# A change to a kernel

A Trainium2 kernel in Tile for eight cores. Each change is traced through the code before it is run; then its result is given, and at the end why.

## The inputs

From the reference program:

~~~python
kernel_name = 'mk_early_fusion_d1_tok_img1024_r4_8daf4b'
~~~

The reference program's inputs, by name, type and shape, before any split over the cores:

~~~text
x: bfloat16 [32, 3, 96, 96]
txt: bfloat16 [32, 32, 256]
L0_tok_ln1_g: bfloat16 [768]
L0_tok_ln1_b: bfloat16 [768]
L0_tok_W_proj: bfloat16 [768, 256]
L0_tok_b_proj: bfloat16 [256]
L0_tok_ln2_g: bfloat16 [256]
L0_tok_ln2_b: bfloat16 [256]
L0_tok_cls_token: bfloat16 [1, 1, 256]
L0_tok_pos_emb: bfloat16 [1, 37, 256]
L0_attn_q_w: bfloat16 [16, 64, 256]
L0_attn_q_b: bfloat16 [16, 1, 64]
L0_attn_k_w: bfloat16 [16, 64, 256]
L0_attn_k_b: bfloat16 [16, 1, 64]
L0_attn_v_w: bfloat16 [16, 64, 256]
L0_attn_v_b: bfloat16 [16, 1, 64]
L0_attn_l_w: bfloat16 [256, 1024]
L0_attn_l_b: bfloat16 [1, 256]
L0_ffn_w_g: bfloat16 [256, 8]
L0_ffn_c_fc: bfloat16 [8, 256, 1024]
L0_ffn_c_proj: bfloat16 [8, 1024, 256]
~~~

## The kernel

This version passes the check below.

~~~python
from contextlib import ExitStack
from concourse import bass, mybir
BF = mybir.dt.bfloat16
F32 = mybir.dt.float32
U32 = mybir.dt.uint32
ACT = mybir.ActivationFunctionType
ALU = mybir.AluOpType
AX = mybir.AxisListType
PSUM = bass.MemoryType.PSUM
D = 256
NI = 4
S = 69
H = 16
E = 8
C = 128
CAP = 690
EPS = 1e-5
GROUPS = [list(range(8))]
P = 128
T = 3
R = 92
def input_shard_spec():
    ax = ("core_a", "core_b", "hbm")
    return {"x": (ax, None, None, None), "txt": (ax, None, None)}
def kernel(tc, ins, outs):
    with ExitStack() as ctx:
        _body(tc, tc.nc, {k: t[:] for k, t in ins.items()}, outs[0][:], ctx)
def _body(tc, nc, ins, out, ctx):
    pid = nc.gpsimd.partition_id()
    cst = ctx.enter_context(tc.tile_pool(name="cst", bufs=1))
    wk = ctx.enter_context(tc.tile_pool(name="wk", bufs=3))
    ms = ctx.enter_context(ExitStack())
    pas = ctx.enter_context(ExitStack())
    pa = pas.enter_context(tc.tile_pool(name="pa", bufs=1))
    psA = ctx.enter_context(ExitStack())
    mm = psA.enter_context(tc.tile_pool(name="mm", bufs=2, space=PSUM))
    sgp = psA.enter_context(tc.tile_pool(name="sgp", bufs=3, space=PSUM))
    dmp = psA.enter_context(tc.tile_pool(name="dmp", bufs=1, space=PSUM))
    dmy = dmp.tile([P, 512], F32, name="dmy")
    def pair(shape=(P, 2, 512), dt=F32):
        return mm.tile(list(shape), dt, name="pp", tag="pp")
    def bank(shape=(P, 512), dt=F32):
        return sgp.tile(list(shape), dt, name="sg", tag="sg")
    ms.enter_context(tc.manual_schedule())
    sync, act, vec, pool, pe_ = nc.sync, nc.scalar, nc.vector, nc.gpsimd, nc.tensor
    xv = ins["x"].rearrange("b c (h p) v -> c b h (p v)", p=16)
    xs = pa.tile([72, 1536], BF, name="xs")
    for c, eng in enumerate((sync, act, pool)):
        eng.dma_start(out=xs[c * 24:(c + 1) * 24, :], in_=xv[c])
    wp = pa.tile([P, 2, 3, D], BF, name="wp")
    sync.dma_start(out=wp[:], in_=ins["L0_tok_W_proj"].rearrange("(a q c) e -> q a (c e)", a=2, c=3))
    g1 = pa.tile([P, 2, 3], BF, name="g1")
    b1 = pa.tile([P, 2, 3], BF, name="b1")
    act.dma_start(out=g1[:], in_=ins["L0_tok_ln1_g"].rearrange("(a q c) -> q a c", a=2, c=3))
    act.dma_start(out=b1[:], in_=ins["L0_tok_ln1_b"].rearrange("(a q c) -> q a c", a=2, c=3))
    act.preload_act_table_set("natural_log_exp_and_others")
    ones = cst.tile([P, P], BF, name="ones")
    vec.memset(ones[:], 1.0)
    zr = cst.tile([P, 512], BF, name="zr")
    vec.memset(zr[:], 0.0)
    ident = cst.tile([P, P], BF, name="ident")
    pool.memset(ident[:], 1.0)
    pool.affine_select(out=ident[:], in_=ident[:], pattern=[[-1, P]], compare_op=ALU.is_equal, fill=0.0, base=0, channel_multiplier=1)
    def warm(n):
        for _ in range(n):
            pe_.matmul(dmy[:], lhsT=ones[:], rhs=zr[:], start=True, stop=True)
    tr = pa.tile([66, 2, D], BF, name="tr")
    ta = pa.tile([66, 2, D], BF, name="ta")
    tv = ins["txt"].rearrange("(g a) j d -> a j g d", a=2)
    vec.memset(ta[:], 0.0)
    for a in range(2):
        sync.dma_start(out=tr[a * 33:a * 33 + 32], in_=tv[a])
        pool.dma_start(out=tr[a * 33 + 32:a * 33 + 33], in_=ins["L0_tok_cls_token"][0].unsqueeze(1).broadcast_to([1, 2, D]))
    for a in range(2):
        pool.dma_start(out=ta[a * 33 + 32:a * 33 + 33], in_=ins["L0_tok_pos_emb"][0, 0:1, :].unsqueeze(1).broadcast_to([1, 2, D]))
    pos = pa.tile([72, D], BF, name="pos")
    for a in range(2):
        pool.dma_start(out=pos[a * 36:(a + 1) * 36, :], in_=ins["L0_tok_pos_emb"][0, 1:37, :])
    def bload(name, src, p, n, eng):
        t = pa.tile([p, n], BF, name=name)
        eng.dma_start(out=t[:], in_=src.partition_broadcast(p))
        return t
    bp = pa.tile([1, D], BF, name="bp")
    act.dma_start(out=bp[:], in_=ins["L0_tok_b_proj"].unsqueeze(0))
    g2 = bload("g2", ins["L0_tok_ln2_g"], 72, D, act)
    b2 = bload("b2", ins["L0_tok_ln2_b"], 72, D, act)
    lb = bload("lb", ins["L0_attn_l_b"].rearrange("o d -> (o d)"), 72, D, sync)
    wqkv = []
    def wload(nm):
        t = pa.tile([P, 8, D], BF, name=f"w{nm}")
        sync.dma_start(out=t[:], in_=ins[f"L0_attn_{nm}_w"].rearrange("h p d -> (h p) d").rearrange("(m r) d -> r m d", r=P))
        wqkv.append(t)
    wload("q")
    wload("k")
    qb = pa.tile([P, 8], BF, name="qb")
    kb = pa.tile([P, 8], BF, name="kb")
    sync.dma_start(out=qb[:], in_=ins["L0_attn_q_b"].rearrange("(m a) o p -> (a o p) m", a=2))
    sync.dma_start(out=kb[:], in_=ins["L0_attn_k_b"].rearrange("(m a) o p -> (a o p) m", a=2))
    wload("v")
    vb = bload("vb", ins["L0_attn_v_b"].rearrange("h o p -> (h o p)"), P, 1024, sync)
    wl = pa.tile([P, 2, 1024], BF, name="wl")
    sync.dma_start(out=wl[:], in_=ins["L0_attn_l_w"].rearrange("(a r) f -> r a f", r=P))
    wg = cst.tile([P, 2, E], BF, name="wg")
    sync.dma_start(out=wg[:], in_=ins["L0_ffn_w_g"].rearrange("(k p) e -> p k e", p=P))
    w1 = []
    w2 = []
    def eload(e):
        a = cst.tile([P, 2, 1024], BF, name=f"w1_{e}")
        b = cst.tile([P, 8, D], BF, name=f"w2_{e}")
        sync.dma_start(out=a[:], in_=ins["L0_ffn_c_fc"][e].rearrange("(k p) f -> p k f", p=P))
        sync.dma_start(out=b[:], in_=ins["L0_ffn_c_proj"][e].rearrange("(f p) d -> p f d", p=P))
        w1.append(a)
        w2.append(b)
    def rsqrt(dst, var, eps=EPS):
        act.activation(out=dst, in_=var, func=ACT.Ln, bias=eps)
        act.activation(out=dst, in_=dst, func=ACT.Exp, scale=-0.5)
    xT = pa.tile([P, 2, NI, 96], BF, name="xT")
    kT = pa.tile([P, 8, NI, 96], BF, name="kT")
    vec.memset(xT[:, :, :, S:96], 0.0)
    vec.memset(kT[:, :, :, S:96], 0.0)
    warm(7)
    xp = pa.tile([P, 2, 3, NI, 36], BF, name="xp")
    xq = pa.tile([P, 2, 3, NI, 36], BF, name="xq")
    xr = [pa.tile([72, 6, 8, 16], BF, name=f"xr{a}") for a in range(2)]
    wpg = pa.tile([P, 2, 3, D + 2], BF, name="wpg")
    g1f = pa.tile([P, 2, 3], F32, name="g1f")
    bb = pa.tile([P, 6, 72], BF, name="bb")
    pool.memset(wpg[:, :, :, D:D + 1], 1.0)
    pool.tensor_copy(out=g1f[:], in_=g1[:])
    pool.tensor_copy(out=bb[:], in_=b1[:].rearrange("p a c -> p (a c)").unsqueeze(2).broadcast_to([P, 6, 72]))
    def wscale(j, eng):
        a, c = divmod(j, 3)
        if eng is act:
            act.mul(out=wpg[:, a, c, 0:D], in_=wp[:, a, c, :], mul=g1f[:, a, c:c + 1])
        else:
            eng.tensor_scalar(out=wpg[:, a, c, 0:D], in0=wp[:, a, c, :], scalar1=g1f[:, a, c:c + 1], scalar2=None, op0=ALU.mult)
    psx = [bank((P, 1024), BF) for a in range(2)]
    for a in range(2):
        vec.tensor_copy(out=xr[a][:], in_=xs[:, a * 768:(a + 1) * 768].rearrange("p (y w q) -> p w y q", y=8, w=6))
        for w in range(6):
            pe_.transpose(psx[a][:, w * 72:(w + 1) * 72], xr[a][:, w].rearrange("p y q -> p (y q)"), ident[:72, :72])
    for a in range(2):
        pv = psx[a][:, 0:432].rearrange("p (w z h) -> p z h w", h=6, z=12)
        vec.tensor_copy(out=xp[:, a].rearrange("p c b (h w) -> p (c b) h w", w=6), in_=pv)
    for j, eng in enumerate((vec, vec, vec, vec, act, act)):
        wscale(j, eng)
    for a in range(2):
        act.activation(out=xq[:, a], in_=xp[:, a], func=ACT.Square)
    h = [pa.tile([72, D], F32, name=f"h{j}") for j in range(4)]
    tps, sps = bank(), bank()
    zp = pair()
    zb = [zp[:, 0], zp[:, 1]]
    cols = lambda t, j, g: t[:, j // 3, j % 3, 2 * g:2 * g + 2, :].rearrange("p b s -> p (b s)")
    for j in range(6):
        pe_.matmul(tps[:72, 0:D], lhsT=bb[:, j, :], rhs=wp[:, j // 3, j % 3, :], start=(j == 0), stop=False)
    pe_.matmul(tps[:72, 0:D], lhsT=ones[0:1, :72], rhs=bp[:], start=False, stop=True)
    for j in range(6):
        pe_.matmul(sps[:72, 0:D], lhsT=ones[:, :72], rhs=wpg[:, j // 3, j % 3, 0:D], start=(j == 0), stop=(j == 5))
    sT = pa.tile([72, 2, D], F32, name="sT")
    act.copy(out=sT[:, 0, :], in_=sps[:72, 0:D])
    act.copy(out=sT[:, 1, :], in_=tps[:72, 0:D])
    for g in range(2):
        for j in range(6):
            pe_.matmul(zb[g][:72, 0:D + 1], lhsT=cols(xp, j, g), rhs=wpg[:, j // 3, j % 3, 0:D + 1], start=(j == 0), stop=(j == 5))
    sm = bank()
    for g in range(2):
        for j in range(6):
            pe_.matmul(sm[:72, g:g + 1], lhsT=cols(xq, j, g), rhs=ones[:, 0:1], start=(j == 0), stop=(j == 5))
    pb = pa.tile([72, D], F32, name="pb")
    ln = {}
    def stats(key, srcs, go=True):
        p, n = srcs[0].shape[0], len(srcs)
        st = wk.tile([R, n, 6], F32, name="st" + key)
        mv = wk.tile([R, n, 2], F32, name="mv" + key)
        rs = wk.tile([R, n], F32, name="rs" + key)
        for i, src in enumerate(srcs):
            vec.bn_stats(out=st[:p, i], in_=src)
        for i in range(n):
            vec.bn_aggr(out=mv[:p, i], in_=st[:p, i])
        ln[key] = mv, rs
        if go:
            rsqrt(rs[:p], mv[:p, :, 1])
    def norm(key, i, src, dst):
        p = src.shape[0]
        mv, rs = ln[key]
        vec.tensor_scalar(out=dst, in0=src, scalar1=mv[:p, i, 0:1], scalar2=rs[:p, i:i + 1], op0=ALU.subtract, op1=ALU.mult)
    xh = {}
    def xhat(j, key):
        n = (72, 66)[j % 2]
        xh[j] = wk.tile([72, D], BF, name="xh", bufs=4)
        norm(key, j // 2, h[j][:n], xh[j][:n])
    def xtrans(kind):
        n = (72, 66)[kind]
        ps = bank((P, 2, 512), BF)
        for g in range(2):
            for k in range(2):
                pe_.transpose(ps[:, g, k * 72:k * 72 + n], xh[2 * g + kind][:n, k * P:(k + 1) * P], ident[:n, :n])
        for g in range(2):
            dst = xT[:, :, 2 * g:2 * g + 2, :]
            src = ps[:, g, 0:144].rearrange("p (k x) -> p k x", k=2)[:, :, 0:n].rearrange("p k (a b) -> p k a b", a=2)
            if kind == 0:
                vec.tensor_copy(out=dst[:, :, :, 1:37], in_=src)
            else:
                vec.tensor_copy(out=dst[:, :, :, 37:69], in_=src[:, :, :, 0:32])
                vec.tensor_copy(out=dst[:, :, :, 0:1], in_=src[:, :, :, 32:33])
    for g in range(2):
        pool.tensor_tensor(out=h[2 * g + 1][:66], in0=tr[:, g, :], in1=ta[:, g, :], op=ALU.add)
    pool.tensor_tensor(out=pb[:], in0=pos[:], in1=b2[:], op=ALU.add)
    stats("t", [h[1][:66], h[3][:66]])
    nm = wk.tile([72, 2], F32, name="nm")
    va = wk.tile([72, 2], F32, name="va")
    r1 = wk.tile([72, 2], F32, name="r1")
    for g in range(2):
        vec.tensor_scalar(out=nm[:, g:g + 1], in0=zb[g][:72, D:D + 1], scalar1=-1.0 / 768, scalar2=None, op0=ALU.mult)
    z1 = [wk.tile([72, D], F32, name=f"z1_{g}", bufs=1) for g in range(2)]
    zc = [wk.tile([72, D], F32, name=f"zc_{g}", bufs=1) for g in range(2)]
    vec.tensor_tensor(out=va[:], in0=nm[:], in1=nm[:], op=ALU.mult)
    vec.scalar_tensor_tensor(out=zc[0][:], in0=sT[:, 0, :], scalar=nm[:, 0:1], in1=zb[0][:72, 0:D], op0=ALU.mult, op1=ALU.add)
    vec.scalar_tensor_tensor(out=va[:], in0=sm[:72, 0:2], scalar=1.0 / 768, in1=va[:], op0=ALU.mult, op1=ALU.subtract)
    vec.scalar_tensor_tensor(out=zc[1][:], in0=sT[:, 0, :], scalar=nm[:, 1:2], in1=zb[1][:72, 0:D], op0=ALU.mult, op1=ALU.add)
    vec.tensor_scalar(out=va[:], in0=va[:], scalar1=0.0, scalar2=EPS, op0=ALU.max, op1=ALU.add)
    rsqrt(r1[:], va[:], 0.0)
    wT = [pa.tile([P, 2, 1024], BF, name=f"wT{i}") for i in range(3)]
    wps = {}
    def wtrans(i):
        ps = pair((P, 2, 1024), BF)
        for k in range(2):
            wps[i, k] = ps[:, k]
            for m in range(8):
                pe_.transpose(wps[i, k][:, m * P:(m + 1) * P], wqkv[i][:, m, k * P:(k + 1) * P], ident[:])
    def wevac(i, k, copy):
        copy(out=wT[i][:, k, :], in_=wps[i, k])
    wtrans(0)
    wtrans(1)
    wevac(0, 0, act.copy)
    wevac(0, 1, act.copy)
    for g in range(2):
        vec.scalar_tensor_tensor(out=z1[g][:], in0=zc[g][:], scalar=r1[:, g:g + 1], in1=sT[:, 1, :], op0=ALU.mult, op1=ALU.add)
    stats("z", [z1[0][:], z1[1][:]])
    wtrans(2)
    wevac(1, 0, act.copy)
    wevac(1, 1, act.copy)
    warm(10)
    z2 = [wk.tile([72, D], F32, name=f"z2_{g}", bufs=1) for g in range(2)]
    for g in range(2):
        vec.scalar_tensor_tensor(out=z2[g][:], in0=z1[g][:], scalar=ln["z"][0][:72, g, 0:1], in1=g2[:], op0=ALU.subtract, op1=ALU.mult)
    for g in range(2):
        vec.scalar_tensor_tensor(out=h[2 * g][:], in0=z2[g][:], scalar=ln["z"][1][:72, g:g + 1], in1=pb[:], op0=ALU.mult, op1=ALU.add)
    stats("p", [h[0][:], h[2][:]])
    xhat(1, "t")
    xhat(3, "t")
    xhat(0, "p")
    xhat(2, "p")
    wevac(2, 0, act.copy)
    xtrans(1)
    warm(1)
    xtrans(0)
    warm(2)
    wevac(2, 1, act.copy)
    lT = pa.tile([P, 8, 2, P], BF, name="lT")
    def ltrans(k):
        ps = bank((P, 1024), BF)
        for m in range(8):
            pe_.transpose(ps[:, m * P:(m + 1) * P], wl[:, k, m * P:(m + 1) * P], ident[:])
        act.copy(out=lT[:, :, k, :], in_=ps[:].rearrange("p (m r) -> p m r", m=8))
    hlc = cst.tile([R, T, D], F32, name="hlc")
    def put(src, row):
        n, o = src.shape[0], 0
        while o < n:
            t, p = divmod(row + o, R)
            c = min(n - o, R - p)
            sync.dma_start(out=hlc[p:p + c, t, :], in_=src[o:o + c])
            o += c
    for e in range(4):
        eload(e)
    for j in (1, 3, 0, 2):
        n = (72, 66)[j % 2]
        hl = pa.tile([72, D], F32, name=f"hl{j}")
        pool.tensor_tensor(out=hl[:n], in0=h[j][:n], in1=lb[:n], op=ALU.add)
        for a in range(2):
            row = (j // 2 * 2 + a) * S
            if j % 2 == 0:
                put(hl[a * 36:(a + 1) * 36], row + 1)
            else:
                put(hl[a * 33:a * 33 + 32], row + 37)
                put(hl[a * 33 + 32:a * 33 + 33], row)
    qT = pa.tile([P, 8, NI, S], BF, name="qT")
    v, vz = {}, {}
    qb8 = pa.tile([P, 8], F32, name="qb8")
    kbf = pa.tile([P, 8], F32, name="kbf")
    pool.tensor_scalar(out=qb8[:], in0=qb[:], scalar1=0.125, scalar2=None, op0=ALU.mult)
    pool.tensor_copy(out=kbf[:], in_=kb[:])
    xTc = xT[:, :, :, 0:S]
    xTp = xT[:].rearrange("p k i s -> p k (i s)")
    def qk(m):
        for i in range(2):
            ps = bank()
            for k in range(2):
                pe_.matmul(ps[:, 0:NI * S], lhsT=wT[i][:, k, m * P:(m + 1) * P], rhs=xTc[:, k], start=(k == 0), stop=(k == 1))
            pv = ps[:, 0:NI * S].rearrange("p (i s) -> p i s", s=S)
            if i == 0:
                act.activation(out=qT[:, m], in_=pv, func=ACT.Identity, bias=qb8[:, m:m + 1], scale=0.125)
            else:
                vec.tensor_scalar(out=kT[:, m, :, 0:S], in0=pv, scalar1=kbf[:, m:m + 1], scalar2=None, op0=ALU.add)
    PIECES = (((0, 0, 32, 0), (0, 32, 32, 32), (0, 64, 32, 64), (1, 0, 32, 96)),
              ((1, 32, 64, 0), (2, 0, 64, 64)),
              ((2, 64, 32, 0), (3, 0, 32, 32), (3, 32, 32, 64), (3, 64, 32, 96)))
    VPARTS = (((0, 0, 69), (1, 96, 32)), ((1, 0, 37), (2, 64, 64)), ((2, 0, 5), (3, 32, 69)))
    for t in range(T):
        for i, p0, c in VPARTS[t]:
            if (t, i) != (0, 0):
                vz[t, i] = pa.tile([P, 1024], BF, name=f"vz{t}{i}")
                pool.memset(vz[t, i][:], 0.0)
    def vproj(t, g):
        if g == 0:
            v[t] = pa.tile([P, 1024], BF, name=f"v{t}")
        ps = bank()
        for k in range(2):
            pe_.matmul(ps[:], lhsT=xTp[:, k, t * P:(t + 1) * P], rhs=wT[2][:, k, g * 512:(g + 1) * 512], start=(k == 0), stop=(k == 1))
        act.copy(out=v[t][:, g * 512:(g + 1) * 512], in_=ps[:])
    def vcopy(t):
        vec.tensor_tensor(out=v[t][:], in0=v[t][:], in1=vb[:], op=ALU.add)
        for i, p0, c in VPARTS[t]:
            if (t, i) != (0, 0):
                sync.dma_start(out=vz[t, i][p0:p0 + c], in_=v[t][p0:p0 + c])
    cT = pa.tile([P, 8, NI * S], BF, name="cT")
    exs, en, sps_, mxs, sms = {}, {}, {}, {}, {}
    def fill(ps, n):
        for _ in range(n):
            pe_.matmul(ps, lhsT=ones[:], rhs=zr[:], start=True, stop=True)
    def scores(t, g, n=0):
        sp = pair()
        fill(sp[:, 0], n)
        sps_[t, g] = sp
        for a in range(4):
            m = g * 4 + a
            for (i, s0, n, p0) in PIECES[t]:
                for par in range(2):
                    r = slice(par * 64, par * 64 + 64)
                    pe_.matmul(sp[p0:p0 + n, par, a * S:(a + 1) * S], lhsT=kT[r, m, i, s0:s0 + n], rhs=qT[r, m, i, :], start=True, stop=True)
    def smax(t, g):
        spv = sps_[t, g][:, :, 0:4 * S].rearrange("p b (a q) -> p b a q", q=S)
        mx = wk.tile([P, 2, 4], F32, name="mx")
        vec.tensor_reduce(out=mx[:], in_=spv, axis=AX.X, op=ALU.max)
        mxs[t, g] = mx
    def sexp(t, g):
        spv, mx = sps_[t, g][:, :, 0:4 * S].rearrange("p b (a q) -> p b a q", q=S), mxs[t, g]
        sd = wk.tile([P, 2, 4, S], F32, name="sd", bufs=2)
        vec.tensor_tensor(out=sd[:], in0=spv, in1=mx[:].unsqueeze(3).broadcast_to([P, 2, 4, S]), op=ALU.subtract)
        exs[t, g] = wk.tile([P, 2, 4, S], BF, name="ex", bufs=6)
        act.activation(out=exs[t, g][:], in_=sd[:], func=ACT.Exp)
    def ssum(t, g):
        sm_ = wk.tile([P, 2, 4], F32, name="sum")
        vec.tensor_reduce(out=sm_[:], in_=exs[t, g][:], axis=AX.X, op=ALU.add)
        sms[t, g] = sm_
    def scale(t, g):
        sm_ = sms[t, g]
        rc = wk.tile([P, 2, 4], F32, name="rc")
        vec.reciprocal(out=rc[:], in_=sm_[:])
        eng = vec if (t, g) == (0, 1) else pool
        en[t, g] = wk.tile([P, 2, 4, S], BF, name="en", bufs=6)
        eng.tensor_tensor(out=en[t, g][:], in0=exs[t, g][:], in1=rc[:].unsqueeze(3).broadcast_to([P, 2, 4, S]), op=ALU.mult)
    def context(i, g, copy):
        ts = [t for t in range(T) if i in [q[0] for q in VPARTS[t]]]
        cp = bank()
        for a in range(4):
            for t in ts:
                for par in range(2):
                    c = (2 * a + par) * 64
                    src, n = (v[t], S) if (t, i) == (0, 0) else (vz[t, i], P)
                    pe_.matmul(cp[par * 64:par * 64 + 64, a * S:(a + 1) * S], lhsT=src[:n, g * 512 + c:g * 512 + c + 64], rhs=en[t, g][:n, par, a, :], start=(t == ts[0]), stop=(t == ts[-1]))
        copy(out=cT[:, g * 4:(g + 1) * 4, i * S:(i + 1) * S], in_=cp[:, 0:4 * S].rearrange("p (a s) -> p a s", s=S))
    iot8 = cst.tile([R, E], F32, name="iot8")
    pool.iota(iot8[:], pattern=[[1, E]], base=0, channel_multiplier=0, allow_small_or_imprecise_dtypes=True)
    tri = cst.tile([R, R], BF, name="tri")
    pool.memset(tri[:], 1.0)
    pool.affine_select(out=tri[:], in_=tri[:], pattern=[[1, R]], compare_op=ALU.is_gt, fill=0.0, base=0, channel_multiplier=-1)
    iot = cst.tile([R, C], BF, name="iot")
    pool.iota(iot[:], pattern=[[1, C]], base=1, channel_multiplier=0, allow_small_or_imprecise_dtypes=True)
    rm_all = cst.tile([R, 8, 8], F32, name="rm_all")
    pool.memset(rm_all[:], 1.0)
    pool.affine_select(out=rm_all[:], in_=rm_all[:], pattern=[[1, 8], [-1, 8]], compare_op=ALU.is_gt, fill=0.0, base=0, channel_multiplier=0)
    rmask = cst.tile([R, 8], F32, name="rmask")
    pool.tensor_copy(out=rmask[:], in_=rm_all[:, bass.ds(pid, 1), :].rearrange("p a b -> p (a b)"))
    h2 = cst.tile([R, T, D], F32, name="h2")
    x2 = cst.tile([R, T, D], BF, name="x2")
    top = cst.tile([R, T, 8], F32, name="top")
    tix = cst.tile([R, T, 8], U32, name="tix")
    mkb = cst.tile([R, T, 3, E], BF, name="mkb")
    lg = cst.tile([R, T, E], F32, name="lg")
    x2T, lp = {}, {}
    def post1(t):
        op = bank()
        for m in range(8):
            pe_.matmul(op[:R, 0:D], lhsT=cT[:, m, t * R:(t + 1) * R], rhs=lT[:, m, :, :].rearrange("p a b -> p (a b)"), start=(m == 0), stop=(m == 7))
        vec.tensor_tensor(out=h2[:, t], in0=op[:R, 0:D], in1=hlc[:, t, :], op=ALU.add)
        stats(f"f{t}", [h2[:, t]])
    def post2(t):
        norm(f"f{t}", 0, h2[:, t], x2[:, t])
        ps = bank((P, 1024), BF)
        for k in range(2):
            pe_.transpose(ps[:, k * R:(k + 1) * R], x2[:, t, k * P:(k + 1) * P], ident[:R, :R])
        x2T[t] = wk.tile([P, 2, R], BF, name="x2T")
        return ps
    def post3(t, ps):
        vec.tensor_copy(out=x2T[t][:].rearrange("p k r -> p (k r)"), in_=ps[:, 0:2 * R])
        lp[t] = bank()
        for k in range(2):
            pe_.matmul(lp[t][:R, 0:E], lhsT=x2T[t][:, k, :], rhs=wg[:, k, :], start=(k == 0), stop=(k == 1))
    def post4(t):
        vec.tensor_copy(out=lg[:, t], in_=lp[t][:R, 0:E])
    def post5(t):
        vec.max(out=top[:, t], in_=lg[:, t])
    def post6(t):
        vec.max_index(out=tix[:, t], in_max=top[:, t], in_values=lg[:, t])
    for m in range(4):
        qk(m)
    scores(2, 0, 2)
    smax(2, 0)
    qk(4)
    qk(5)
    scores(1, 0)
    vproj(2, 0)
    sexp(2, 0)
    smax(1, 0)
    vproj(2, 1)
    sexp(1, 0)
    qk(6)
    qk(7)
    scores(2, 1)
    smax(2, 1)
    ssum(2, 0)
    vproj(1, 0)
    sexp(2, 1)
    scale(2, 0)
    vcopy(2)
    vproj(1, 1)
    scores(1, 1)
    smax(1, 1)
    ssum(1, 0)
    vproj(0, 0)
    sexp(1, 1)
    scale(1, 0)
    vproj(0, 1)
    scores(0, 0)
    ltrans(0)
    smax(0, 0)
    vcopy(1)
    ssum(2, 1)
    sexp(0, 0)
    scale(2, 1)
    ltrans(1)
    scores(0, 1)
    warm(5)
    context(3, 0, act.copy)
    context(2, 0, act.copy)
    smax(0, 1)
    vcopy(0)
    for e in range(4, E):
        eload(e)
    ssum(1, 1)
    sexp(0, 1)
    scale(1, 1)
    warm(3)
    context(3, 1, act.copy)
    ssum(0, 0)
    scale(0, 0)
    warm(2)
    context(1, 0, act.copy)
    context(0, 0, act.copy)
    context(2, 1, act.copy)
    ssum(0, 1)
    scale(0, 1)
    context(1, 1, act.copy)
    context(0, 1, vec.tensor_copy)
    post1(2)
    post1(0)
    post1(1)
    warm(3)
    p = post2(2)
    post3(2, p)
    warm(1)
    p = post2(0)
    post4(2)
    post5(2)
    post3(0, p)
    warm(2)
    p = post2(1)
    post6(2)
    post4(0)
    post3(1, p)
    post5(0)
    post4(1)
    post6(0)
    post5(1)
    post6(1)
    vec.tensor_tensor(out=mkb[:, :, 0:2, :], in0=iot8[:].unsqueeze(1).unsqueeze(1).broadcast_to([R, T, 2, E]), in1=tix[:, :, 0:2].unsqueeze(3).broadcast_to([R, T, 2, E]), op=ALU.is_equal)
    vec.tensor_tensor(out=mkb[:, :, 2, :], in0=mkb[:, :, 0, :], in1=mkb[:, :, 1, :], op=ALU.add)
    warm(4)
    p2 = cst.tile([R, T, 2], F32, name="p2")
    pe = cst.tile([R, T], F32, name="pe")
    vec.tensor_tensor(out=pe[:], in0=top[:, :, 1], in1=top[:, :, 0], op=ALU.subtract)
    act.activation(out=pe[:], in_=pe[:], func=ACT.Exp)
    sl = cst.tile([R, T, E], F32, name="sl")
    rks = cst.tile([R, T, 2, E], F32, name="rks")
    rkb = bank()
    rk = rkb[:R, 0:T * 3 * E].rearrange("p (t a e) -> p t a e", t=T, a=3)
    for t in range(T):
        for b in range(t + 1):
            pe_.matmul(rk[:, t].rearrange("p a e -> p (a e)"), lhsT=(tri[:] if b == t else ones[:R, :R]), rhs=mkb[:, b].rearrange("p a e -> p (a e)"), start=(b == 0), stop=(b == t))
    vec.scalar_tensor_tensor(out=sl[:], in0=rk[:, :, 2, :], scalar=1.0, in1=mkb[:, :, 2, :], op0=ALU.add, op1=ALU.mult)
    act.copy(out=rks[:], in_=rk[:, :, 0:2, :])
    cn = bank()
    for b in range(T):
        pe_.matmul(cn[:, 0:2 * E], lhsT=ones[:R, :P], rhs=mkb[:, b, 0:2, :].rearrange("p a e -> p (a e)"), start=(b == 0), stop=(b == T - 1))
    cnt = cst.tile([P, 2 * E], F32, name="cnt")
    act.copy(out=cnt[:], in_=cn[:, 0:2 * E])
    warm(2)
    every = cst.tile([P, 8, 2 * E], F32, name="every")
    with tc.collective(replica_groups=GROUPS, shared_outs=[every[:]], sems=1) as cc:
        (recv,) = cc.sems
        inc = cc.remote_dma_broadcast_einops(every[:], cnt[:], remote_sem=recv, repeat="R p f -> S p R f")
        cc.wait_inc(recv, inc, acquire=[every[:]])
    psA.close()
    pas.close()
    ep = ctx.enter_context(tc.tile_pool(name="ep", bufs=3, reuse_waits="tile"))
    hp = ctx.enter_context(tc.tile_pool(name="hp", bufs=3, space=PSUM))
    yp = ctx.enter_context(tc.tile_pool(name="yp", bufs=4, space=PSUM))
    drm = ctx.enter_context(tc.tile_pool(name="drm", bufs=1, space=bass.MemoryType.DRAM))
    xsel, hss, cws = {}, {}, {}
    pts = {}
    def select(e):
        pt = ep.tile([R, T, C], BF, name="pt")
        for t in range(T):
            nc.vector.tensor_scalar(out=pt[:, t, :], in0=iot[:], scalar1=sl[:, t, e:e + 1], scalar2=None, op0=ALU.is_equal)
        pts[e] = pt
    def dispatch(e):
        pt = pts[e]
        dp = yp.tile([P, 2, C], F32, name="yps", tag="yps")
        for k in range(2):
            for t in range(T):
                nc.tensor.matmul(dp[:, k, :], lhsT=x2[:, t, k * P:(k + 1) * P], rhs=pt[:, t, :], start=(t == 0), stop=(t == T - 1))
        xsel[e] = ep.tile([P, 2, C], BF, name="xsel")
        nc.vector.tensor_copy(out=xsel[e][:], in_=dp[:])
    def up(e):
        hs = ep.tile([P, 8, C], BF, name="hs", bufs=E)
        for q in range(2):
            hps = hp.tile([P, 4, C], F32, name="hps")
            for f in range(4):
                for k in range(2):
                    nc.tensor.matmul(hps[:, f, :], lhsT=w1[e][:, k, (q * 4 + f) * P:(q * 4 + f + 1) * P], rhs=xsel[e][:, k, :], start=(k == 0), stop=(k == 1))
            nc.scalar.activation(out=hs[:, q * 4:q * 4 + 4, :], in_=hps[:], func=ACT.Gelu)
        hss[e] = hs
    def spread(name, src):
        tp = yp.tile([E * T, R], BF, name="yps", tag="yps")
        nc.tensor.transpose(tp[:], src, ident[:R, :R])
        row = ep.tile([E * T, R], BF, name=f"row{name}", bufs=1)
        nc.scalar.copy(out=row[:], in_=tp[:])
        dr = drm.tile([E * T, R], BF, name=f"dr{name}")
        nc.sync.dma_start(out=dr[:], in_=row[:])
        dst = ep.tile([C, E, T * R], BF, name=f"all{name}", bufs=1)
        nc.sync.dma_start(out=dst[:].rearrange("c e r -> c (e r)"), in_=dr[:].rearrange("a r -> (a r)").partition_broadcast(C))
        return dst
    sc = cst.tile([C, 1], F32, name="sc")
    nc.gpsimd.iota(sc[:], pattern=[[0, 1]], base=1, channel_multiplier=1, allow_small_or_imprecise_dtypes=True)
    slb = cst.tile([R, E, T], BF, name="slb")
    select(0)
    select(1)
    dispatch(0)
    nc.gpsimd.tensor_copy(out=slb[:].rearrange("p e t -> p t e"), in_=sl[:])
    dispatch(1)
    select(2)
    up(0)
    slr = spread("s", slb[:].rearrange("p e t -> p (e t)"))
    nc.vector.tensor_scalar(out=p2[:, :, 1], in0=pe[:], scalar1=1.0, scalar2=None, op0=ALU.add)
    nc.vector.reciprocal(out=p2[:, :, 0], in_=p2[:, :, 1])
    nc.vector.tensor_tensor(out=p2[:, :, 1], in0=p2[:, :, 0], in1=pe[:], op=ALU.mult)
    dispatch(2)
    up(1)
    pm = cst.tile([R, T, 2, E], F32, name="pm")
    nc.gpsimd.tensor_tensor(out=pm[:], in0=mkb[:, :, 0:2, :], in1=p2[:].unsqueeze(3).broadcast_to([R, T, 2, E]), op=ALU.mult)
    select(3)
    dispatch(3)
    select(4)
    up(2)
    evw = cst.tile([R, 8, 2 * E], F32, name="evw")
    off = cst.tile([R, 2, E], F32, name="off")
    tot = cst.tile([R, E], F32, name="tot")
    nc.gpsimd.tensor_tensor(out=evw[:], in0=every[:R], in1=rmask[:].unsqueeze(2).broadcast_to([R, 8, 2 * E]), op=ALU.mult)
    nc.vector.tensor_reduce(out=tot[:], in_=every[:R, :, 0:E].rearrange("p r f -> p f r"), axis=AX.X, op=ALU.add)
    dispatch(4)
    up(3)
    select(5)
    nc.vector.tensor_reduce(out=off[:].rearrange("p a e -> p (a e)"), in_=evw[:].rearrange("p r f -> p f r"), axis=AX.X, op=ALU.add)
    nc.vector.tensor_tensor(out=off[:, 1, :], in0=off[:, 1, :], in1=tot[:], op=ALU.add)
    dispatch(5)
    up(4)
    select(6)
    wt = cst.tile([R, T, 2, E], F32, name="wt")
    nc.vector.tensor_tensor(out=wt[:], in0=rks[:], in1=off[:].unsqueeze(1).broadcast_to([R, T, 2, E]), op=ALU.add)
    nc.vector.scalar_tensor_tensor(out=wt[:], in0=wt[:], scalar=float(CAP), in1=pm[:], op0=ALU.is_lt, op1=ALU.mult)
    wte = cst.tile([R, E, T], BF, name="wte")
    nc.vector.tensor_tensor(out=wte[:].rearrange("p e t -> p t e"), in0=wt[:, :, 0, :], in1=wt[:, :, 1, :], op=ALU.add)
    dispatch(6)
    up(5)
    select(7)
    wtr = spread("w", wte[:].rearrange("p e t -> p (e t)"))
    dispatch(7)
    up(6)
    up(E - 1)
    ys = []
    for e in range(E):
        cws[e] = ep.tile([C, T * R], BF, name="cw", bufs=E)
        nc.vector.tensor_scalar(out=cws[e][:], in0=slr[:, e, :], scalar1=sc[:, 0:1], scalar2=None, op0=ALU.is_equal)
        nc.gpsimd.tensor_tensor(out=cws[e][:], in0=cws[e][:], in1=wtr[:, e, :], op=ALU.mult)
        yps = yp.tile([C, D], F32, name="yps", tag="yps")
        for f in range(8):
            nc.tensor.matmul(yps[:], lhsT=hss[e][:, f, :], rhs=w2[e][:, f, :], start=(f == 0), stop=(f == 7))
        y = ep.tile([C, D], BF, name="y", bufs=E)
        nc.scalar.copy(out=y[:], in_=yps[:])
        ys.append(y)
    fin = cst.tile([R, T, D], BF, name="fin")
    gat = ep.tile([R, T, 8, D], BF, name="gat", bufs=1)
    ov = out.rearrange("b s d -> (b s) d").rearrange("(r t p) d -> p t r d", r=8, p=R)
    with tc.collective(replica_groups=GROUPS, shared_outs=[gat[:]], sems=T) as cc:
        inc = {}
        for t in range(T):
            acc = yp.tile([R, D], F32, name="yps", tag="yps")
            for e in range(E):
                nc.tensor.matmul(acc[:], lhsT=cws[e][:, t * R:(t + 1) * R], rhs=ys[e][:], start=(e == 0), stop=(e == E - 1))
            nc.vector.tensor_tensor(out=fin[:, t, :], in0=acc[:], in1=h2[:, t], op=ALU.add)
            inc[t] = cc.remote_dma_broadcast_einops(gat[:, t], fin[:, t, :], remote_sem=cc.sems[t], repeat="R p f -> S p R f")
        for t in range(T):
            cc.wait_inc(cc.sems[t], inc[t], acquire=[gat[:, t]])
            (nc.sync, nc.scalar)[t % 2].dma_start(out=ov[:, t], in_=gat[:, t])
    ms.close()
~~~

## The check

Each version is built for the chip and then run in the instruction-level simulator with its race detector on. The run must end, and the outputs must be finite and agree with the reference within bounds. A version can fail by a data race, a semaphore race, a deadlock, NaN or inf, wrong values, a read of memory that it has not written, or a refusal by the build. The simulator fills memory that was never written with NaN and refuses most reads of bytes that still belong to an earlier tile. Tile gives a tile its slot at its first write; tiles of one tag take their slots in the order in which the code first writes them, while other ready work may be reordered; a deadlock over slots is found when the kernel is built.

## Change 1, to the kernel above

~~~diff
--- before.py
+++ after.py
@@ -561,6 +561,27 @@
         dst = ep.tile([C, E, T * R], BF, name=f"all{name}", bufs=1)
         nc.sync.dma_start(out=dst[:].rearrange("c e r -> c (e r)"), in_=dr[:].rearrange("a r -> (a r)").partition_broadcast(C))
         return dst
+    def beyond():
+        tp = yp.tile([P, 2, T * R], BF, name="yps", tag="yps")
+        for t in range(T):
+            for k in range(2):
+                nc.tensor.transpose(tp[:, k, t * R:(t + 1) * R], x2[:, t, k * P:(k + 1) * P], ident[:R, :R])
+        xo = ep.tile([P, 2, T * R], BF, name="xo", bufs=1)
+        nc.vector.tensor_copy(out=xo[:], in_=tp[:])
+        wo = ep.tile([R, T, E], F32, name="wo", bufs=1)
+        nc.vector.scalar_tensor_tensor(out=wo[:], in0=sl[:], scalar=float(C), in1=wte[:].rearrange("p e t -> p t e"), op0=ALU.is_gt, op1=ALU.mult)
+        for e in range(E):
+            hs = ep.tile([P, 8, T * R], BF, name="hso", bufs=1)
+            for f in range(8):
+                hps = hp.tile([P, T * R], F32, name="hps")
+                for k in range(2):
+                    nc.tensor.matmul(hps[:], lhsT=w1[e][:, k, f * P:(f + 1) * P], rhs=xo[:, k, :], start=(k == 0), stop=(k == 1))
+                nc.scalar.activation(out=hs[:, f, :], in_=hps[:], func=ACT.Gelu)
+            for t in range(T):
+                yps = yp.tile([R, D], F32, name="yps", tag="yps")
+                for f in range(8):
+                    nc.tensor.matmul(yps[:], lhsT=hs[:, f, t * R:(t + 1) * R], rhs=w2[e][:, f, :], start=(f == 0), stop=(f == 7))
+                nc.vector.scalar_tensor_tensor(out=h2[:, t], in0=yps[:], scalar=wo[:, t, e:e + 1], in1=h2[:, t], op0=ALU.mult, op1=ALU.add)
     sc = cst.tile([C, 1], F32, name="sc")
     nc.gpsimd.iota(sc[:], pattern=[[0, 1]], base=1, channel_multiplier=1, allow_small_or_imprecise_dtypes=True)
     slb = cst.tile([R, E, T], BF, name="slb")
@@ -586,6 +607,12 @@
     evw = cst.tile([R, 8, 2 * E], F32, name="evw")
     off = cst.tile([R, 2, E], F32, name="off")
     tot = cst.tile([R, E], F32, name="tot")
+    both = cst.tile([1, E], F32, name="both")
+    nc.gpsimd.tensor_tensor(out=both[:], in0=cnt[0:1, 0:E], in1=cnt[0:1, E:2 * E], op=ALU.add)
+    most = cst.tile([1, 1], F32, name="most")
+    nc.vector.tensor_reduce(out=most[:], in_=both[:], axis=AX.X, op=ALU.max)
+    mosti = cst.tile([1, 1], mybir.dt.int32, name="mosti")
+    nc.gpsimd.tensor_copy(out=mosti[:], in_=most[:])
     nc.gpsimd.tensor_tensor(out=evw[:], in0=every[:R], in1=rmask[:].unsqueeze(2).broadcast_to([R, 8, 2 * E]), op=ALU.mult)
     nc.vector.tensor_reduce(out=tot[:], in_=every[:R, :, 0:E].rearrange("p r f -> p f r"), axis=AX.X, op=ALU.add)
     dispatch(4)
@@ -607,6 +634,7 @@
     wtr = spread("w", wte[:].rearrange("p e t -> p (e t)"))
     dispatch(7)
     up(6)
+    most_n = nc.values_load(mosti[0:1, 0:1], engines=(mybir.EngineType.PE, mybir.EngineType.Activation, mybir.EngineType.DVE), min_val=0, max_val=T * R)
     up(E - 1)
     ys = []
     for e in range(E):
@@ -623,12 +651,15 @@
     gat = ep.tile([R, T, 8, D], BF, name="gat", bufs=1)
     ov = out.rearrange("b s d -> (b s) d").rearrange("(r t p) d -> p t r d", r=8, p=R)
     with tc.collective(replica_groups=GROUPS, shared_outs=[gat[:]], sems=T) as cc:
-        inc = {}
+        inc, acc = {}, {}
         for t in range(T):
-            acc = yp.tile([R, D], F32, name="yps", tag="yps")
+            acc[t] = yp.tile([R, D], F32, name="yps", tag="yps")
             for e in range(E):
-                nc.tensor.matmul(acc[:], lhsT=cws[e][:, t * R:(t + 1) * R], rhs=ys[e][:], start=(e == 0), stop=(e == E - 1))
-            nc.vector.tensor_tensor(out=fin[:, t, :], in0=acc[:], in1=h2[:, t], op=ALU.add)
+                nc.tensor.matmul(acc[t][:], lhsT=cws[e][:, t * R:(t + 1) * R], rhs=ys[e][:], start=(e == 0), stop=(e == E - 1))
+        with tc.If(most_n > C):
+            beyond()
+        for t in range(T):
+            nc.vector.tensor_tensor(out=fin[:, t, :], in0=acc[t][:], in1=h2[:, t], op=ALU.add)
             inc[t] = cc.remote_dma_broadcast_einops(gat[:, t], fin[:, t, :], remote_sem=cc.sems[t], repeat="R p f -> S p R f")
         for t in range(T):
             cc.wait_inc(cc.sems[t], inc[t], acquire=[gat[:, t]])
~~~

### Trace

1. The hunks, in order.
 - Hunk 1 defines `beyond()`. It uses tag `yps` (one `tp`, then 24 `yps`), tag `hps` (64 tiles) and new `ep` tiles `xo`, `wo`, `hso` with `bufs=1`. It reads `x2`, `sl`, `wte`, `w1`, `w2` and updates `h2` in place.
 - Hunk 2 adds `both`, `most`, `mosti` in `cst`, reading `cnt[0:1]`.
 - Hunk 3 adds `values_load` of `mosti` on PE, Activation and DVE.
 - Hunk 4 keeps three `acc[t]` tiles alive together, puts `tc.If(most_n > C)` around `beyond()`, and moves the `fin` additions after it.

2. Meaning of the branch. `sl` is `(rk + 1) * mask`, so a chosen token holds 1, 2, ... up to the local count of that expert, and others hold 0. `select` compares against `iot` = 1..128. A token with `sl` = 129 therefore matches no column and gets nothing from the main path. `wo` is `(sl > 128) * wte`, so token 128 is served only by the main path and token 129 only by `beyond`. Nothing is counted twice. `wte` already carries the `CAP` test and the gate weight.

3. Condition. `cnt` holds column sums of `mkb` slots 0 and 1, with `lhsT=ones[:R, :P]`, so every partition of `cnt` holds the full local counts, partition 0 included. `both[e]` is the sum of the two halves, equal to the largest `sl` of expert e. The maximum over 8 columns goes to `most`, then to int32. The range is 0 to 276 = `T * R`, which matches `max_val`. Counts are small integers, exact in fp32. `most > 128` holds exactly when some `sl > 128`.

4. Operands of hunk 2. The gpsimd add and gpsimd copy touch SBUF only, as required by the Trainium skill's PSUM page, which bars that engine from PSUM. `cnt` is written by `act.copy` before the collective and is never rewritten; the earlier broadcast only reads it. The chain gpsimd, DVE, gpsimd crosses engines, but all three are tile accesses that Tile tracks. `mosti` is written before the load on every path.

5. Could the register load hang? PE, ACT and DVE load after `up(6)`. The value depends on `cnt`, one Pool add, one DVE reduction and one Pool cast. The DVE reduction is issued before the DVE's own load, and the Pool cast needs no later PE or ACT work. The Pool queue ahead of it holds `pm`, which needs `p2` from earlier DVE lines. No cycle forms.

6. `tp`: `[P, 2, 276]` bf16 is 1104 bytes, within a 2 KiB bank. The six transposes write columns `k * 276 + t * 92`, 92 at a time: offsets 0, 276, 92, 368, 184, 460. All starts and lengths are even, so every pair is an aligned word, the condition under which the Trainium skill's PSUM page says each element lands at its own address. All 552 elements are written before `xo` copies them. The bits cleared by a transpose matter to no open accumulation in this bank.

7. `hps`: `[P, 276]` fp32 is 1104 bytes; the tag's earlier shape `[P, 4, 128]` fp32 is 2048, so the slot size stays one bank. PSUM stays at 3 + 4 = 7 banks. For f = 0, 3, 7 the columns of `w1[e]` are 0:128, 384:512, 896:1024, in bounds of 1024. The free size 276 is below 512, and contraction is 128 in two steps with start and stop set.

8. Down projection: `hs[:, f, t * R:(t + 1) * R]` for t = 0, 1, 2 covers 0:92, 92:184, 184:276. The output is `[92, 256]`, 1 KiB. Contraction over f = 0..7 matches `w2[e]`'s eight slices. The DVE update has one PSUM input (`yps`), one SBUF input (`h2`), and scalar `wo[:, t, e:e + 1]` in fp32; only one tensor comes from PSUM. SBUF inputs start at partition 0.

9. Slots of `yps`: do three held `acc` tiles starve `beyond`? There are 4 slots. The eight expert `yps` tiles are each released after `nc.scalar.copy`. `acc[0..2]` take three slots and `tp` the fourth. The first `yps` in `beyond` needs a slot while all three `acc` are still to be read. Under a strict rotation it would take `acc[0]`'s slot, whose reader follows the branch: a hang. Tile's allocation is from a free pool, however, so the slot that `tp` gives up after the `xo` copy serves each later `yps` in turn. With one slot, trip (e=0, t=0) writes, DVE reads, (0, 1) reuses, on to (7, 2). DVE never needs a later PE result, so the chain moves.

10. `hso` with `bufs=1`: for e = 1 the first Gelu write waits for e = 0's last matmul at t = 2. PE issues those before or beside the e = 1 `hps` matmuls in code order, and three `hps` slots let PE run ahead only to f = 2. PE's wait at f = 3 is for ACT, ACT's wait is for PE work already issued. It advances.

11. Lifetimes: `wte` is assigned well before the call, so the closure name exists. `w1`, `w2` and `x2` are in `cst`, never released. `xo`, `wo` and `hso` add 1104 + 96 + 4416 bytes to `ep`, about 57 KB in all, inside what `pas.close()` frees (the q, k, v weights and their transposes alone give 24 KiB, with `vz`, `v`, `wl`, `lT`, `kT`, `qT`, `cT` and more beyond). Space closes.

12. The branch not taken: `h2` keeps its value, `acc[t]` is finished, and `fin` follows. Written only in the branch, `xo`, `wo` and `hso` are read only there, so no unwritten bytes escape. The engines in the body are PE, ACT and DVE, exactly those loaded with `most_n`; no DMA or Pool instruction sits inside. Semaphore accounting around the branch is Tile's.

13. Cores may branch differently. Each broadcast of `fin[:, t, :]` follows the local addition, and peers wait on `cc.sems[t]`, so a slower core only delays others. Counts `inc[t]` are unchanged at one broadcast per t.

14. Weighing. Arithmetic and bounds close in steps 2 to 8. The riskiest new access is the `yps` reuse beside three live `acc` tiles, closed by the fourth slot returning after the `xo` copy and each `h2` update. A smaller remaining doubt is a branch inside the collective block, for which the printed lines show no conflict. The forecast is a pass.

Verdict before the run: it passes the check (chance of passing: 70 in 100).

### Result

The version deadlocked.

~~~text
concourse.bass_interp.DeadlockException: Deadlock detected!
Tile yps_1603 (needed by I-1602, BassTileConditionalBlock from kernel.py::659) is waiting for a slot of tag 'yps' (without tag= or offset=, a tile's tag is its name) of pool 'yp' (bufs=4); only 3 of that tag's slots are held (by yps_1575, yps_1584, yps_1593), but this control-flow block can't start until as many are free as its body uses.
If the tiles on a line above must be live at the same time, raise bufs= for their tag or give some of them another tag.
Core 0, ins I-2118, InstTensorTensor from kernel.py::662 deadlocked waiting for instruction I-2097, InstTensorScalarPtr from kernel.py::584 to complete in instruction I-2118
Core 0, ins I-2118, InstTensorTensor from kernel.py::662 deadlocked waiting for instruction I-1602, BassTileConditionalBlock from kernel.py::659 to start in instruction I-2118
Core 0, ins I-2119, InstRemoteDMABroadcastHostgenTriggerAnt from kernel.py::663 deadlocked waiting for instruction I-2118, InstTensorTensor from kernel.py::662 to complete in instruction I-2119
Core 0, ins I-2120, InstTensorTensor from kernel.py::662 deadlocked waiting for instruction I-2107, InstTensorScalarPtr from kernel.py::584 to complete in instruction I-2120
Core 0, ins I-2120, InstTensorTensor from kernel.py::662 deadlocked waiting for instruction I-2118, InstTensorTensor from kernel.py::662 to start in instruction I-2120
Core 0, ins I-2121, InstRemoteDMABroadcastHostgenTriggerAnt from kernel.py::663 deadlocked waiting for instruction I-2120, InstTensorTensor from kernel.py::662 to complete in instruction I-2121
Core 0, ins I-2121, InstRemoteDMABroadcastHostgenTriggerAnt from kernel.py::663 deadlocked waiting for instruction I-2119, InstRemoteDMABroadcastHostgenTriggerAnt from kernel.py::663 to start in instruction I-2121
Core 0, ins I-2122, InstTensorTensor from kernel.py::662 deadlocked waiting for instruction I-2120, InstTensorTensor from kernel.py:
~~~

## Trying a fix

The message says that the block of line 659, `with tc.If(most_n > C):`, cannot start: `yps_1603` wants a slot of `yps` (`bufs=4`) while `yps_1575`, `yps_1584` and `yps_1593`, the three `acc[t]`, hold three. `beyond` writes `tp` and 24 `yps`, so its need is likely all four slots, and the one free slot is not enough. The `acc` tiles are released only after line 662, whose I-2118 waits for that block and for I-2097, the body's `h2` update of line 584. That closes the cycle. Step 9 let one slot serve the body in turn, but the block can't start until as many slots are free as its body uses. Hunk 4 set this off. While the `acc[t]` are written before the branch, go unused in its body and share tag `yps` with it, each `acc[t]` must be read for the last time before the branch. Adding it into fp32 `h2` there does so without more PSUM. `hps` tiles are all read before the branch.

~~~diff
--- before.py
+++ after.py
@@ -657,8 +657,9 @@
             for e in range(E):
                 nc.tensor.matmul(acc[t][:], lhsT=cws[e][:, t * R:(t + 1) * R], rhs=ys[e][:], start=(e == 0), stop=(e == E - 1))
+            nc.vector.tensor_tensor(out=h2[:, t], in0=acc[t][:], in1=h2[:, t], op=ALU.add)
         with tc.If(most_n > C):
             beyond()
         for t in range(T):
-            nc.vector.tensor_tensor(out=fin[:, t, :], in0=acc[t][:], in1=h2[:, t], op=ALU.add)
+            nc.vector.tensor_copy(out=fin[:, t, :], in_=h2[:, t])
             inc[t] = cc.remote_dma_broadcast_einops(gat[:, t], fin[:, t, :], remote_sem=cc.sems[t], repeat="R p f -> S p R f")
         for t in range(T):
~~~

All three `acc` tiles are released by DVE additions that precede the branch, so all four `yps` slots can be free at its entry. `h2` then holds residual plus main path, the body adds its terms, and `fin` is rounded to bf16 once, as before. No tile or bank is added. The remaining risk is a second fault that the deadlock hid, in the branch inside the collective or in the register load. Chance of passing: 84 in 100.

The patched version passed the check.

The run confirms that the build ends and the check passes with all `acc` tiles read before the branch; the patched version was not run on a chip. The result does not show whether any core took the branch, so the arithmetic of `beyond()` rests on the trace. The patch cures the fault for the check. It keeps the whole change and gives up only the direct write of `fin`, adding one copy per `t`.

## Why change 1 failed

The deciding rule comes from the message: a control-flow block "can't start until as many are free as its body uses". One slot of the tag was free, so the need, which is not printed, must exceed one.

Before the change no block stood between an `acc` tile's matmuls and its addition. The addition could run as soon as its sum was complete, and each slot returned without waiting for anything later in the code.

On a chip. The build stops while the instructions are being ordered, so no program exists and nothing reaches a chip.

The trace in hindsight. Step 9 went wrong. It asked the right question, "do three held `acc` tiles starve `beyond`?", counted three held and one free correctly, then closed with "the slot that `tp` gives up after the `xo` copy serves each later `yps` in turn". That holds for straight-line code, but `beyond()` is called under `tc.If`, which is scheduled as one unit.

Step 14 repeats the false closing and calls the branch "a smaller remaining doubt", although the branch is what makes the shared tag fatal. Step 12 tests the semaphores and the unwritten tiles around the branch, not its slots.

The need is not one slot for each tile that the body writes. The patched version passed with 25 tiles of `yps` in the body on four slots, and eight of `hso` on the single slot of step 10.

To carry over. When a conditional block is put between the write and the last read of live tiles, check whether its body draws on their tag, and count the free slots against what the whole body needs at its start rather than against reuse inside it.
